# A change to a kernel

A Trainium2 kernel in raw Bass. Each change is traced through the code before it is run; then its result is given, and at the end why.

## The inputs

From the reference program:

~~~python
kernel_name = 'mk_flamingo_gated_d1_seqx_r4_68bb3c'
~~~

The reference program's inputs, by name, type and shape:

~~~text
x: float32 [16, 112, 512]
ctx_512: float32 [16, 375, 128]
g_xattn: float32 [1]
g_ffn: float32 [1]
L0_xattn_Wq: float32 [2048, 512]
L0_xattn_w_kc_q: float32 [16, 128, 384]
L0_xattn_w_kc_kv: float32 [16, 128, 128]
L0_xattn_W_qr: float32 [16, 384, 64]
L0_xattn_W_kr: float32 [16, 128, 64]
L0_xattn_Wo: float32 [512, 2048]
L0_ffn_gate_w: float32 [64, 512]
L0_ffn_gu_w: float32 [64, 256, 512]
L0_ffn_dp_w: float32 [64, 512, 128]
L0_ffn_sh_gate_w: float32 [128, 512]
L0_ffn_sh_up_w: float32 [128, 512]
L0_ffn_sh_down_w: float32 [512, 128]
L0_ffn_sh_gate1_w: float32 [1, 512]
~~~

## The kernel

This version passes the check below. Parts that the changes do not touch are left out, as marked.

~~~python
from contextlib import ExitStack
import numpy as np
import concourse.bass as bass
from concourse import mybir
F32 = mybir.dt.float32
F32R = mybir.dt.float32r
I32 = mybir.dt.int32
U32 = mybir.dt.uint32
ALU = mybir.AluOpType
ACT = mybir.ActivationFunctionType
AX_X = mybir.AxisListType.X
B, S, C = 16, 112, 512
L, D = 375, 128
H, K, Q, R = 16, 128, 384, 64
E, I, TOP = 64, 128, 8
# ... lines 16 to 23 stand in the diff
GT = GB * S
ROWS = H * S
RT = ROWS // P
TR = 96
MT = 3
CAP = TR * MT
# ... lines 30 to 34 left out
def rope_tables(length, dim):
    inv = (1.0 / np.float32(10000.0) ** (np.arange(0, dim, 2, dtype=np.float32) / np.float32(dim))).astype(np.float32)
    f = (np.arange(length, dtype=np.float32)[:, None] * inv[None, :]).astype(np.float32)
    sin = np.repeat(np.sin(f), 2, axis=-1).astype(np.float32)
    cos = np.repeat(np.cos(f), 2, axis=-1).astype(np.float32)
    return sin, cos
# ... lines 41 to 49 stand in the diff
    return {
        "c_cos_q": qt(cq), "c_sin_q": qt(sr), "c_cos_k": lt(ck), "c_sin_k": lt(skn),
        "c_ident": np.eye(P, dtype=np.float32),
        "c_before": tri,
        "c_ones": np.ones((S, P), np.float32),
        "c_expert": np.tile(np.arange(E, dtype=np.float32), (S, 1)),
        "c_token": np.ascontiguousarray(np.arange(B * S, dtype=np.float32).reshape(B, S).T),
        "c_minus_half": np.full((P, 1), -0.5, np.float32),
        "c_table": np.stack([B * S + np.arange(ENTRIES, dtype=np.float32) % CAP,
                             np.zeros(ENTRIES, np.float32)], axis=1),
        "c_expert_entries": np.tile(np.arange(E, dtype=np.float32) * CAP, (S, 1)),
# ... lines 61 to 68 stand in the diff
TURN_LAG, ATTEND_LAG = 4, 2
# ... lines 70 to 79 stand in the diff
NY = 2 * MT
GT_P, GT_R = STATIC // P, STATIC // TR
def between(g, slot):
# ... lines 83 to 99 stand in the diff
    g, t = n // (GB * RT), n % (GB * RT) + 2
    return "dve" if g == NG - 1 and HALF <= t else "pool"
# ... lines 102 to 116 left out
def build(nc, a, out):
    with ExitStack() as ctx:
        def kept(name, shape, dt=F32):
            return ctx.enter_context(nc.sbuf_tensor(name, shape, dt))
        def sem(name):
# ... lines 122 to 127 stand in the diff
        cos_q = kept("cos_q", [QW, QC, S])
        sin_q = kept("sin_q", [QW, QC, S])
        cos_k = kept("cos_k", [LP, LJ, D])
        sin_k = kept("sin_k", [LP, LJ, D])
        ident = kept("ident", [P, P])
        before = kept("before", [S, S])
        ones = kept("ones", [S, P])
        expert = kept("expert", [S, E])
# ... lines 136 to 148 left out
        wq = [sb(f"wq{i}", [P, CJ, K]) for i in range(NW)]
        wcq = [sb(f"wcq{i}", [K, Q]) for i in range(NW)]
        m_w = [sb(f"m_w{i}", [QW, QC, D]) for i in range(NW)]
        wq_s = [[sb(f"wq_s{i}{p}", [P, CJ, K], F32R) for p in "hl"] for i in range(2)]
        wcq_s = [[sb(f"wcq_s{i}{p}", [K, Q], F32R) for p in "hl"] for i in range(2)]
# ... lines 154 to 172 left out
        rank_sb = sb("rank_sb", [S, E])
        behind = sb("behind", [S, E])
        scratch_e = sb("scratch_e", [S, TOP, E])
        top = sb("top", [S, TOP])
        top_i = sb("top_i", [S, TOP], U32)
        pair = sb("pair", [S, 3, TOP])
# ... lines 179 to 190 left out
            q_sin = turn_sb("q_sin", [QW, QC, GT])
        prob = [sb(f"prob{i}", [P, L]) for i in range(NP)]
        prob_t = [[sb(f"prob_t{i}{p}", [LP, LJ, TB * P], F32R) for p in "hl"] for i in range(2)]
        with ExitStack() as fold:
# ... lines 195 to 199 left out
            folded = [fsb(f"folded{i}", [P, C]) for i in range(NF)]
# ... lines 201 to 228 left out
        s_fold_v, s_fold_a = sem("s_fold_v"), sem("s_fold_a")
        s_st = [sem(f"s_fold_st{i}") for i in range(NF)]
        s_wo = [sem(f"s_wo{i}") for i in range(NO)]
# ... lines 232 to 237 stand in the diff
        s_bn1, s_rs1, s_nm1 = sem("s_bn1"), sem("s_rs1"), sem("s_nm1")
        s_bn2, s_rs2, s_nm2 = sem("s_bn2"), sem("s_rs2"), sem("s_nm2")
        s_xt, s_xhi, s_xlow = sem("s_xt"), sem("s_xhi"), sem("s_xlow")
        s_wq_hi, s_wq_lo, s_wcq_hi, s_wcq_lo = sem("s_wq_hi"), sem("s_wq_lo"), sem("s_wcq_hi"), sem("s_wcq_lo")
        s_qp, s_hk_hi, s_hk_lo = sem("s_qp"), sem("s_hk_hi"), sem("s_hk_lo")
        s_ql, s_rope, s_radd = sem("s_ql"), sem("s_rope"), sem("s_radd")
# ... lines 244 to 250 left out
        s_x2tr, s_x2t, s_sh, s_sh_a, s_route = sem("s_x2tr"), sem("s_x2t"), sem("s_sh"), sem("s_sh_a"), sem("s_route")
# ... lines 252 to 287 left out
        def sync(sp):
            sp.dma_start(ident[:], a["c_ident"]).then_inc(s_first, 16)
            sp.dma_start(minus_half[:], a["c_minus_half"]).then_inc(s_first, 16)
            def load_x(b):
                if b >= NX:
# ... lines 293 to 307 stand in the diff
                    if n >= NW:
                        sp.wait_ge(s_qd, n - NW + 1)
                    sp.wait_ge(s_st[h % NF], 16 * (h // NF + 1))
                    sp.dma_start(m_w[n % NW][:], m_dram[h].rearrange("p (c d) -> p c d", d=D)).then_inc(s_mw_ld[n % NW], 16)
# ... lines 312 to 326 left out
            def finish(step, b):
                if step == "norm":
                    sp.wait_ge(s_nm2, b + 1)
                    sp.dma_start(xn2_dram[b * S:(b + 1) * S, :], xn2[:]).then_inc(s_xn2_st, 16)
                if step == "shared":
                    sp.wait_ge(s_route, NR * (b + 1))
                    sp.dma_start(out[b * S:(b + 1) * S, :], x_sb[b % NX][:]).then_inc(s_base_st[b % NX], 16)
# ... lines 334 to 339 left out
            for dst, src in ((cos_q, "c_cos_q"), (sin_q, "c_sin_q"), (cos_k, "c_cos_k"), (sin_k, "c_sin_k")):
                sp.dma_start(dst[:], a[src]).then_inc(s_const, 16)
# ... lines 342 to 345 left out
            for h in range(H):
                if h % 2:
# ... lines 348 to 354 stand in the diff
                load_wo(h)
# ... lines 356 to 359 left out
            for dst, src in ((before, "c_before"), (ones, "c_ones"), (expert, "c_expert"), (token, "c_token"),
                             (expert_entries, "c_expert_entries"), (expert_behind, "c_expert_behind"),
                             (token_w, "token_w"), (shared_out, "shared_out")):
                sp.dma_start(dst[:], a[src]).then_inc(s_late, 16)
            sp.dma_start(table, a["c_table"]).then_inc(s_zero, 16)
# ... lines 365 to 368 left out
                    load_v(p * H + h + NV)
# ... lines 370 to 378 stand in the diff
                        load_mw(g * H + h - 2 + NW)
                    for step, b in between(g, 2 * h + 1):
                        finish(step, b)
# ... lines 382 to 389 stand in the diff
                            load_x(b + GB)
# ... lines 391 to 397 left out
                sp.dma_start(w_dp[x % NE][:], a["w_dp"][x]).then_inc(s_ew[x % NE], 16)
# ... lines 399 to 410 stand in the diff
            for rows, m in ((rows_p, P), (rows_r, TR)):
                sp.dma_start(rows[:].rearrange("n g m w -> n g (m w)"),
                             table[0:STATIC, :].rearrange("(g n m) w -> n g (m w)", g=2, m=m)).then_inc(s_index, 16)
# ... lines 414 to 427 left out
        def tensor(pe):
            def products(out_ap, weights, moving, first, last):
                (wh, wl), (mh, ml) = weights, moving
                pe.matmul(out_ap, wh, mh, start=first, stop=False)
                pe.matmul(out_ap, wh, ml, start=False, stop=False)
                return pe.matmul(out_ap, wl, mh, start=False, stop=last)
# ... lines 434 to 444 left out
            def turn_context(b):
# ... lines 446 to 450 left out
                elif b == B - GB + 1:
                    pe.wait_ge(s_route, NR * (B - GB))
# ... lines 453 to 457 left out
                    m = pe.transpose(bank[7][:, j * LP:(j + 1) * LP], kv_full[:, j, :], ident[0:LP, 0:LP])
# ... lines 459 to 465 stand in the diff
                    pe.wait_ge(s_xlow, (g + 1) * GB)
                    if g == 0:
                        pe.wait_ge(s_fold_a, H)
                        pe.wait_ge(s_fold_v, H)
                    else:
                        pe.wait_ge(s_exp, g * GB * RT)
                for j in range(CJ):
                    m = products(bank[0][:, 0:GT], [w[:, j, :] for w in wq_s[n % 2]],
                                 [x[:, j, :, :].rearrange("p b s -> p (b s)") for x in xn_t], j == 0, j == CJ - 1)
# ... lines 475 to 499 stand in the diff
                if t == 0:
# ... lines 501 to 507 left out
            def turn_tile(b, t):
                n = b * RT + t
                bk = 3 + n % 2
# ... lines 511 to 519 left out
            def attend(g, b, blk):
                n, width = b * NBK + blk, min(TB, RT - TB * blk) * P
                bk = 5 + n % 2
# ... lines 523 to 559 left out
            def finish(step, b, bk):
                if step == "turn":
                    pe.wait_ge(s_nm2, b + 1)
                    if b % GB == 0 and b < B - GB:
                        pe.wait_ge(s_x2, b + GB)
                    elif b == B - 2:
                        pe.wait_ge(s_x2, B)
                    elif b == B - GB:
                        pe.wait_ge(s_kt_lo, B - 1)
                    elif b < B - 1:
                        pe.wait_ge(s_route, NR * b)
                    else:
                        pe.wait_ge(s_x2t, b)
                    for j in range(CJ):
                        m = pe.transpose(bank[7][:, j * S:(j + 1) * S], xn2[:, j * P:(j + 1) * P], ident[0:S, 0:S])
# ... lines 575 to 589 stand in the diff
            for b in range(GB):
                turn_x(b)
            pe.wait_ge(s_fold_qr, 32)
            for h in range(H):
                bk = h % 8
                if h >= 8:
                    if h % 2:
                        pe.wait_ge(s_fold_v, (h - 8) // 2 + 1)
# ... lines 598 to 606 left out
            for h in range(H):
                bk = h % 8
# ... lines 609 to 615 left out
            for g in range(NG):
# ... lines 617 to 629 left out
                for t in range(GB * RT + ALL_LAGS):
                    if t < GB * RT:
# ... lines 632 to 639 stand in the diff
                        b, blk = attend_at(t)
                        attend(g, g * GB + b, blk)
                    if t < GB * RT:
                        b, i = g * GB + t // RT, t % RT
                        if i == 7 and b + GB < B:
                            turn_x(b + GB)
# ... lines 646 to 653 stand in the diff
            pe.matmul(bank[7][0:S, 0:E], ones[:, 0:S], count[:], start=True, stop=True).then_inc(s_total, 1)
# ... lines 655 to 665 left out
            def turn(x):
                for n in tiles_for(x):
                    bk = n % 3
# ... lines 669 to 720 left out
        def vector(dve):
# ... lines 722 to 740 left out
            def rope_context(b):
                hd = D // 2
                high, low = kv_r[b % 2]
# ... lines 744 to 752 left out
                dve.tensor_tensor(kv_full[:], kv_full[:], kv_tmp[:], ALU.add).then_inc(s_krope, 1)
# ... lines 754 to 756 left out
                dve.tensor_copy(high[:], kv_full[:]).then_inc(s_krope, 1)
                dve.wait_ge(s_krope, 6 * b + 5)
                dve.tensor_tensor(low[:], kv_full[:], high[:], ALU.subtract).then_inc(s_krope, 1)
            def turn_context(b):
# ... lines 761 to 787 stand in the diff
                dve.tensor_tensor(q_t[1][:, :, h, :], bank[5][:, 0:GT].rearrange("p (b s) -> p b s", b=GB),
                                  q_t[0][:, :, h, :], ALU.subtract).then_inc(s_qd_lo, 1)
            def score_tile(n):
# ... lines 791 to 794 left out
                dve.tensor_reduce(row_max[:, i:i + 1], bank[n % 3][:, 0:L], AX_X, ALU.max, negate=True).then_inc(s_max, 1)
# ... lines 796 to 808 left out
            def split_low(b, t):
                n = b * RT + t
                high, low = (p[:, :, (t % TB) * P:(t % TB + 1) * P] for p in prob_t[(b * NBK + t // TB) % 2])
# ... lines 812 to 848 left out
            def choose(b):
                at, lg = NR * b, logit[:, 0:E]
# ... lines 851 to 868 left out
                dve.tensor_copy(entry[b % 2][:, :, 0], token[:, b:b + 1].to_broadcast([S, TOP])).then_inc(s_route, 1)
            def place(b):
                at, ranks = NR * b, bank[7][0:S, 0:E]
                dve.wait_ge(s_sh, 4 * b + 2)
                dve.tensor_tensor(rank_sb[:], ranks, expert_entries[:], ALU.add).then_inc(s_route, 1)
                dve.scalar_tensor_tensor(behind[:], ranks, float(CAP), expert_behind[:], ALU.is_ge, ALU.mult)\
                   .then_inc(s_route, 1)
                dve.wait_ge(s_route, at + R_RANKED)
# ... lines 877 to 886 stand in the diff
                if step == "norm":
                    st = ln_stats[b % GB]
                    if b:
                        dve.wait_ge(s_xn2_st, 16 * b)
                        dve.wait_ge(s_x2tr, b)
                    dve.wait_ge(s_rs2, 2 * (b + 1))
                    dve.tensor_scalar(xn2[:], x_sb[b % NX][:], st[:, 6:7], st[:, 0:1], ALU.subtract, ALU.mult)\
                       .then_inc(s_nm2, 1)
                if step in ("router", "router out"):
                    router_out(b, bk)
                if step == "choose":
                    choose(b)
                if step == "place":
                    place(b)
                if step == "shared":
                    dve.wait_ge(s_sh, 4 * (b + 1))
                    dve.tensor_scalar(small[:, 1:2], small[:, 0:1], 1.0, 0.5, ALU.add, ALU.mult).then_inc(s_route, 1)
                    dve.wait_ge(s_route, at + R_POS + 1)
                    dve.tensor_tensor(small[:, 2:3], small[:, 1:2], tanh_g[0:S, 1:2], ALU.mult).then_inc(s_route, 1)
                    dve.wait_ge(s_route, at + R_POS + 2)
                    dve.scalar_tensor_tensor(x_sb[b % NX][:], bank[bk][0:S, :], small[:, 2:3], x_sb[b % NX][:],
                                             ALU.mult, ALU.add).then_inc(s_route, 1)
# ... lines 909 to 920 left out
            for h in range(1, H, 2):
# ... lines 922 to 928 stand in the diff
                dve.wait_ge(s_st[n % NF], 16 * (n // NF))
                dve.tensor_copy(folded[n % NF][:], bank[h % 8][:]).then_inc(s_fold_v, 1)
            turn_context(0)
# ... lines 932 to 938 stand in the diff
                    for step, b in between(g, 2 * h):
                        finish(step, b, 6)
# ... lines 941 to 946 left out
                for t in range(GB * RT + ALL_LAGS):
# ... lines 948 to 950 left out
                    if t < GB * RT:
# ... lines 952 to 959 stand in the diff
# ... lines 960 to 963 left out
                    if t < GB * RT:
# ... lines 965 to 970 left out
                        if b + GB < B:
# ... lines 972 to 975 left out
# ... lines 976 to 983 stand in the diff
            dve.wait_ge(s_total, 1)
            dve.tensor_reduce(total[:, 0:1], bank[7][0:S, 0:E], AX_X, ALU.max).then_inc(s_rounds, 1)
# ... lines 986 to 989 left out
            dve.tensor_scalar(total[:, 2:3], total[:, 1:2], ROUND, -ROUND, ALU.add, ALU.add).then_inc(s_rounds, 1)
# ... lines 991 to 999 left out
            def turn(x):
                for n in tiles_for(x):
                    high, low = (t[:, :, n % NXG * P:(n % NXG + 1) * P] for t in xg_t)
# ... lines 1003 to 1005 left out
            def split_expert(x):
                high, low = w_gu_s[x % 2]
                dve.wait_ge(s_ws_a, 2 * x + 1)
                dve.tensor_tensor(low[:], w_gu[x % NE][:], high[:], ALU.subtract).then_inc(s_ws_v, 1)
                high, low = w_dp_s[x % 3]
# ... lines 1011 to 1054 left out
        def scalar(act):
            def turn_x(b):
                act.wait_ge(s_xt, b + 1)
                if b >= GB:
                    act.wait_ge(s_qp, b // GB * H)
                act.activation(xn_t[0][:, :, b % GB, :], bank[7][:, 0:CJ * S].rearrange("p (j s) -> p j s", j=CJ),
                               ACT.Copy).then_inc(s_xhi, 1)
            def turn_context(b):
                act.wait_ge(s_kt, b + 1)
                if b >= 2:
# ... lines 1065 to 1080 stand in the diff
                    act.wait_ge(s_ql, QC * (n - 1))
                act.activation(q_hk[n % 2][0][:], bank[0][:, 0:GT], ACT.Copy).then_inc(s_hk_hi, 1)
# ... lines 1083 to 1092 left out
            def exponentials(n):
# ... lines 1094 to 1098 left out
                act.activation(prob[i][:], bank[n % 3][:, 0:L], ACT.Exp, bias=row_max[:, i:i + 1],
                               accum_out=row_sum[:, i:i + 1]).then_inc(s_exp, 1)
# ... lines 1101 to 1132 left out
            def finish(step, b, bk):
                if step == "turn":
                    act.wait_ge(s_x2tr, b + 1)
                    if b:
                        act.wait_ge(s_sh, 4 * (b - 1) + 1)
                    act.activation(xn2_t[:], bank[7][:, 0:CJ * S].rearrange("p (j s) -> p j s", j=CJ), ACT.Copy)\
                       .then_inc(s_x2t, 1)
                if step in ("router", "router out"):
                    router_out(b, bk)
                if step == "choose":
# ... lines 1143 to 1149 stand in the diff
            act.dma_start(wkr[:], a["w_kr"]).then_inc(s_fold_qr, 16)
# ... lines 1151 to 1154 left out
            for h in range(0, H, 2):
# ... lines 1156 to 1162 stand in the diff
                    act.wait_ge(s_fold, n + 1)
                    act.wait_ge(s_st[n % NF], 16 * (n // NF))
                    act.activation(folded[n % NF][:], bank[h % 8][:], ACT.Copy).then_inc(s_fold_a, 1)
                    act.wait_ge(s_fold_a, (H + h) // 2 + 1)
                else:
                    act.wait_ge(s_fold_v, (H + h) // 2 + 1)
                act.dma_start(v_dram[h], folded[n % NF][:]).then_inc(s_st[n % NF], 16)
            turn_context(0)
            for g in range(NG):
# ... lines 1172 to 1185 left out
                for t in range(GB * RT + ALL_LAGS):
# ... lines 1187 to 1194 stand in the diff
                    if 0 <= t - TURN_LAG < GB * RT:
# ... lines 1196 to 1200 left out
                    if t < GB * RT:
                        b, i = g * GB + t // RT, t % RT
                        if i == 7 and b + GB < B:
                            turn_x(b + GB)
# ... lines 1205 to 1212 stand in the diff
            def turn(x):
                for n in tiles_for(x):
# ... lines 1215 to 1217 left out
                    act.activation(xg_t[0][:, :, n % NXG * P:(n % NXG + 1) * P],
                                   bank[n % 3][:].rearrange("p (j t) -> p j t", j=CJ), ACT.Copy).then_inc(s_et_a, 1)
# ... lines 1220 to 1253 left out
            def body(eng, r, x):
# ... lines 1255 to 1260 left out
                eng.activation(y_sb[0][:], bank[6][0:TR, :], ACT.Copy, scale=l_entry[:, 1:2]).then_inc(lp["y"], 1)
            behind_loop(act, body)
        def gpsimd(pool):
            def spread(st, s_bn, s_rs, b):
                pool.wait_ge(s_bn, 2 * (b + 1))
                pool.tensor_scalar(st[:, 0:1], st[:, 7:8], EPS, None, ALU.add).then_inc(s_rs, 1)
# ... lines 1267 to 1280 stand in the diff
                if SCALED[n][0] == "pool":
                    pool.wait_ge(s_inv, n + 1)
                    pool.tensor_scalar(prob[i][:], prob[i][:], row_inv[:, i:i + 1], None, ALU.mult)\
# ... lines 1284 to 1287 left out
            def finish(step, b):
                half = {"scatter low": range(TOP // 2), "scatter high": range(TOP // 2, TOP)}.get(step, ())
                for k in half:
                    if k % (TOP // 2) == 0:
                        pool.wait_ge(s_route, NR * b + R_POS)
                        pool.wait_ge(s_zero, 48)
                    pool.indirect_dma_start(table, bass.IndirectOffsetOnAxis(ap=pos_i[b % 2][:, k:k + 1], axis=0),
                                            entry[b % 2][:, k, :], None).then_inc(s_tab[b % 2], 16)
# ... lines 1296 to 1298 left out
            split_wq(0)
# ... lines 1300 to 1305 stand in the diff
                    for step, b in between(g, 2 * h):
                        finish(step, b)
                    for step, b in between(g, 2 * h + 1):
                        finish(step, b)
# ... lines 1310 to 1317 stand in the diff
                        b, i = g * GB + t // RT, t % RT
# ... lines 1319 to 1326 stand in the diff
            pool.wait_ge(s_index_v, 1)
# ... lines 1328 to 1334 left out
            def add(x):
# ... lines 1336 to 1374 left out
def lay_out(x, ctx_512, g_xattn, g_ffn, L0_xattn_Wq, L0_xattn_w_kc_q, L0_xattn_w_kc_kv, L0_xattn_W_qr, L0_xattn_W_kr,
            L0_xattn_Wo, L0_ffn_gate_w, L0_ffn_gu_w, L0_ffn_dp_w, L0_ffn_sh_gate_w, L0_ffn_sh_up_w, L0_ffn_sh_down_w,
            L0_ffn_sh_gate1_w):
    cut = lambda w: np.asarray(w).T.reshape(CJ, P, -1).transpose(1, 0, 2)
    arrays = {
        "x": np.asarray(x).reshape(B * S, C),
# ... lines 1381 to 1388 stand in the diff
        "token_w": cut(np.concatenate([np.asarray(w) for w in (L0_ffn_gate_w, L0_ffn_sh_gate1_w, L0_ffn_sh_gate_w,
                                                               L0_ffn_sh_up_w)])),
        "shared_out": np.asarray(L0_ffn_sh_down_w).T,
# ... lines 1392 to 1407 left out
~~~

## The check

Each version is built for the chip and then run in the instruction-level simulator with its race detector on. The run must end, and the outputs must be finite and agree with the reference within bounds. A version can fail by a data race, a semaphore race, a deadlock, NaN or inf, wrong values, a read of memory that it has not written, or a refusal by the build. The simulator fills memory that was never written with NaN and refuses most reads of bytes that still belong to an earlier tile.

## Change 1, to the kernel above

~~~diff
--- before.py
+++ after.py
@@ -16,8 +16,10 @@
 EPS = 1e-5
 P = 128
 CJ = C // P
-QC = 4
+QC = 3
 QW = Q // QC
+QH = Q // 2
+PERM = np.concatenate([np.arange(QW), QH + np.arange(QW), np.arange(QW, QH), QH + np.arange(QW, QH)])
 LJ, LP = 3, L // 3
 GB = 4
 NG = B // GB
@@ -41,9 +43,10 @@
 def shape_constants():
     sq, cq = rope_tables(S, Q)
     sk, ck = rope_tables(L, D)
-    half = Q // 2
-    sr = np.concatenate([-sq[:, :half], sq[:, half:]], axis=1)
+    sr = np.concatenate([-sq[:, :QH], sq[:, QH:]], axis=1)
     skn = np.concatenate([-sk[:, :D // 2], sk[:, D // 2:]], axis=1)
+    cq, sr = cq[:, PERM], sr[:, PERM]
+    sr[:, 2 * QW:] = np.concatenate([sr[:, -QW // 2:], sr[:, 2 * QW:-QW // 2]], axis=1)
     qt = lambda a: np.ascontiguousarray(a.T.reshape(QC, QW, S).transpose(1, 0, 2))
     lt = lambda a: np.ascontiguousarray(a.reshape(LJ, LP, D).transpose(1, 0, 2))
     tri = np.triu(np.ones((S, S), np.float32), 1)
@@ -61,8 +64,6 @@
         "c_expert_behind": np.tile(STATIC - CAP + np.arange(E, dtype=np.float32) * (ROUNDS * TR - CAP), (S, 1)),
         "c_pad_rows": np.zeros((CAP, C), np.float32),
     }
-ORDER = (0, 2, 1, 3)
-PLACE_OF = {c: i for i, c in enumerate(ORDER)}
 NQ = NG * H
 NBK = -(-RT // 4)
 TB = 4
@@ -70,10 +71,10 @@
 ALL_LAGS = TURN_LAG + ATTEND_LAG + 1
 HALF = GB // 2 * RT + ALL_LAGS
 PASSES = [tuple(range(g * GB, (g + 1) * GB)) for g in range(NG - 1)] + [(B - 4, B - 3), (B - 2, B - 1)]
-STEPS = ("norm", "turn", "router", "choose", "place", "shared", "scatter low", "scatter high")
-SLOTS = (1, 3, 5, 7, 7, 9, 9, 11)
-NR = 29
-R_LOGIT, R_VALUE, R_SHARED, R_MASK, R_SHIFT, R_RANKED, R_POS = 1, 2, 3, 7, 9, 15, 26
+STEPS = ("norm", "turn", "router", "choose", "rank", "place", "shared", "scatter low", "scatter high")
+SLOTS = (0, 1, 3, 4, 6, 7, 8, 9, 11)
+NR = 24
+R_LOGIT, R_VALUE, R_SHARED, R_MASK, R_SHIFT, R_RANKED, R_POS = 1, 2, 3, 7, 9, 15, 21
 NF, NO, NX, NW, NV, NP = 6, 4, 8, 2, 4, 4
 NE = 3
 NXG = RING * CAP // P
@@ -83,17 +84,14 @@
     if g == 0:
         return []
     return [(step, (g - 1) * GB + i) for i in range(GB) for at, step in zip(SLOTS, STEPS) if 8 * i + at == slot]
-def late_step(t):
-    n = (t - HALF) // 2
-    if t <= HALF or (t - HALF) % 2 == 0 or n >= 2 * len(STEPS):
-        return None
-    return STEPS[n % len(STEPS)], B - GB + n // len(STEPS)
-LATE_LEFT = [(STEPS[n % len(STEPS)], B - GB + n // len(STEPS))
-             for n in range((GB * RT + ALL_LAGS - HALF) // 2, 2 * len(STEPS))]
+LATE = {HALF + 2 + n * 3 // 2: (STEPS[n % len(STEPS)], B - GB + n // len(STEPS)) for n in range(2 * len(STEPS))}
 B1, B2 = B - 2, B - 1
-END = ([(s, B1, 6) for s in STEPS[:3]] + [(s, B2, 5) for s in STEPS[:2]] + [(s, B1, 6) for s in STEPS[3:6]]
-       + [("router in", B2, 5)] + [(s, B1, 6) for s in STEPS[6:]] + [("router out", B2, 5)]
+END = ([(s, B1, 6) for s in STEPS[:3]] + [(s, B2, 5) for s in STEPS[:2]] + [(s, B1, 6) for s in STEPS[3:7]]
+       + [("router in", B2, 5)] + [(s, B1, 6) for s in STEPS[7:]] + [("router out", B2, 5)]
        + [(s, B2, 5) for s in STEPS[3:]])
+ROPES = 7
+def rope_done(m):
+    return ROPES * (m // QC) + (2, 4, 7)[m % QC]
 def scaled_by(n):
     if n % 2 == 0:
         return "act"
@@ -122,6 +120,8 @@
             return ctx.enter_context(nc.semaphore(name))
         bank = [ctx.enter_context(nc.psum_tensor(f"bank{i}", [P, 512], F32)) for i in range(8)]
         m_dram = nc.dram_tensor("m_dram", [H, QW, QC * D], F32).ap()
+        wq_dram = nc.dram_tensor("wq_dram", [H, 2, P, CJ, K], F32).ap()
+        wcq_dram = nc.dram_tensor("wcq_dram", [H, 2, K, Q], F32).ap()
         v_dram = nc.dram_tensor("v_dram", [H, D, C], F32).ap()
         xn2_dram = nc.dram_tensor("xn2_dram", [B * S + CAP, C], F32).ap()
         table = nc.dram_tensor("table", [ENTRIES, 2], F32).ap()
@@ -232,6 +232,8 @@
         s_x = [sem(f"s_x{i}") for i in range(NX)]
         s_wq_ld = [sem(f"s_wq_ld{i}") for i in range(NW)]
         s_wcq_ld = [sem(f"s_wcq_ld{i}") for i in range(NW)]
+        s_wq_st, s_wcq_st = [[sem(f"s_w{n}_st{i}") for i in range(2)] for n in ("q", "cq")]
+        s_wq_in, s_wcq_in = [[sem(f"s_w{n}_in{i}") for i in range(2)] for n in ("q", "cq")]
         s_mw_ld = [sem(f"s_mw_ld{i}") for i in range(NW)]
         s_vl = [sem(f"s_vl{i}") for i in range(NV)]
         s_kv = sem("s_kv")
@@ -293,15 +295,43 @@
                     sp.wait_ge(s_base_st[b % NX], 16 * (b // NX))
                 sp.dma_start(x_sb[b % NX][:], a["x"][b * S:(b + 1) * S, :]).then_inc(s_x[b % NX], 16)
             def load_wq(n):
-                if n < NQ:
+                if n < H:
                     if n >= NW:
                         sp.wait_ge(s_wq_lo, n - NW + 1)
-                    sp.dma_start(wq[n % NW][:], a["w_q"][n % H]).then_inc(s_wq_ld[n % NW], 16)
+                    sp.dma_start(wq[n % NW][:], a["w_q"][n]).then_inc(s_wq_ld[n % NW], 16)
             def load_wcq(n):
-                if n < NQ:
+                if n < H:
                     if n >= NW:
                         sp.wait_ge(s_wcq_lo, n - NW + 1)
-                    sp.dma_start(wcq[n % NW][:], a["w_cq"][n % H]).then_inc(s_wcq_ld[n % NW], 16)
+                    sp.dma_start(wcq[n % NW][:], a["w_cq"][n]).then_inc(s_wcq_ld[n % NW], 16)
+            def store_wq(n):
+                if n < H:
+                    sp.wait_ge(s_wq_hi, n + 1)
+                    sp.wait_ge(s_wq_lo, n + 1)
+                    for p in range(2):
+                        sp.dma_start(wq_dram[n, p], wq_s[n % 2][p][:].bitcast(F32)).then_inc(s_wq_st[n % 2], 16)
+            def store_wcq(n):
+                if n < H:
+                    sp.wait_ge(s_wcq_hi, n + 1)
+                    sp.wait_ge(s_wcq_lo, n + 1)
+                    for p in range(2):
+                        sp.dma_start(wcq_dram[n, p], wcq_s[n % 2][p][:].bitcast(F32)).then_inc(s_wcq_st[n % 2], 16)
+            def reload_wq(n):
+                if H <= n < NQ:
+                    sp.wait_ge(s_qp, n - 1)
+                    if n == H:
+                        for i in range(2):
+                            sp.wait_ge(s_wq_st[i], 32 * H // 2)
+                    for p in range(2):
+                        sp.dma_start(wq_s[n % 2][p][:].bitcast(F32), wq_dram[n % H, p]).then_inc(s_wq_in[n % 2], 16)
+            def reload_wcq(n):
+                if H <= n < NQ:
+                    sp.wait_ge(s_ql, QC * (n - 1))
+                    if n == H:
+                        for i in range(2):
+                            sp.wait_ge(s_wcq_st[i], 32 * H // 2)
+                    for p in range(2):
+                        sp.dma_start(wcq_s[n % 2][p][:].bitcast(F32), wcq_dram[n % H, p]).then_inc(s_wcq_in[n % 2], 16)
             def load_mw(n):
                 if n < NQ:
                     h = n % H
@@ -348,7 +378,7 @@
                     sp.wait_ge(s_fold_v, h // 2 + 1)
                 else:
                     sp.wait_ge(s_fold_a, h // 2 + 1)
-                sp.dma_start(m_dram[h], folded[h % NF][0:QW, :]).then_inc(s_st[h % NF], 16)
+                sp.dma_start(m_dram[h], folded[h % NF][:, 0:QC * D]).then_inc(s_st[h % NF], 16)
             for n in range(NW):
                 load_mw(n)
             for h in range(NO, H):
@@ -370,9 +400,15 @@
             for g in range(NG):
                 for h in range(H + 2):
                     if h < H:
-                        if g * H + h + 1 < NQ:
-                            load_wq(g * H + h + 1 + NW)
-                        load_wcq(g * H + h + NW)
+                        n = g * H + h
+                        if h == 0 and g == 0:
+                            store_wq(0)
+                        store_wq(n + 1)
+                        load_wq(n + 1 + NW)
+                        reload_wq(n + 1)
+                        store_wcq(n)
+                        load_wcq(n + NW)
+                        reload_wcq(n + 1)
                     for step, b in between(g, 2 * h):
                         finish(step, b)
                     if h >= 2:
@@ -382,8 +418,8 @@
                 for t in range(GB * RT + ALL_LAGS):
                     if g == NG - 1 and t == HALF:
                         passes(NG - 1)
-                    if g == NG - 1 and late_step(t):
-                        finish(*late_step(t))
+                    if g == NG - 1 and LATE.get(t):
+                        finish(*LATE.get(t))
                     if t < GB * RT:
                         b, i = g * GB + t // RT, t % RT
                         if i == 0 and b + GB < B:
@@ -399,12 +435,10 @@
             sp.wait_ge(s_qp, NQ)
             sp.wait_ge(s_ql, QC * NQ)
             sp.wait_ge(s_qd, NQ)
-            sp.wait_ge(s_wq_lo, NQ)
-            sp.wait_ge(s_wcq_lo, NQ)
+            sp.wait_ge(s_wq_lo, H)
+            sp.wait_ge(s_wcq_lo, H)
             for x in range(NE):
                 load_expert(x)
-            for step, b in LATE_LEFT:
-                finish(step, b)
             for step, b, _ in END:
                 finish(step, b)
             wait_attention_over(sp)
@@ -459,7 +493,11 @@
                 m.then_inc(s_kt, 1)
             def project(g, h):
                 n = g * H + h
-                pe.wait_ge(s_wq_lo, n + 1)
+                if g:
+                    pe.wait_ge(s_wq_in[n % 2], 32 * ((n - H) // 2 + 1))
+                else:
+                    pe.wait_ge(s_wq_hi, n + 1)
+                    pe.wait_ge(s_wq_lo, n + 1)
                 if h:
                     pe.wait_ge(s_hk_lo, n)
                 else:
@@ -475,25 +513,30 @@
                 m.then_inc(s_qp, 1)
             def latent(g, h):
                 n = g * H + h
-                pe.wait_ge(s_wcq_lo, n + 1)
+                if g:
+                    pe.wait_ge(s_wcq_in[n % 2], 32 * ((n - H) // 2 + 1))
+                else:
+                    pe.wait_ge(s_wcq_hi, n + 1)
+                    pe.wait_ge(s_wcq_lo, n + 1)
                 pe.wait_ge(s_hk_lo, n + 1)
                 if h == 0 and g:
                     pe.wait_ge(s_pt_lo, g * GB * RT)
                     pe.wait_ge(s_x2, g * GB)
-                for i, c in enumerate(ORDER):
-                    if h:
-                        pe.wait_ge(s_rope, 8 * (n - 1) + 2 * (i + 1))
-                    products(bank[1 + c][0:QW, 0:GT], [w[:, c * QW:(c + 1) * QW] for w in wcq_s[n % 2]],
+                for c in range(QC):
+                    m = QC * n + c
+                    if m >= 4:
+                        pe.wait_ge(s_rope, rope_done(m - 4))
+                    products(bank[1 + m % 4][0:QW, 0:GT], [w[:, c * QW:(c + 1) * QW] for w in wcq_s[n % 2]],
                              [x[:] for x in q_hk[h % 2]], True, True).then_inc(s_ql, 1)
             def to_context(g, h):
                 n = g * H + h
                 pe.wait_ge(s_mw_ld[n % NW], 16 * (n // NW + 1))
                 if h:
                     pe.wait_ge(s_qd_lo, n)
-                for i, c in enumerate(ORDER):
-                    pe.wait_ge(s_radd, QC * n + i + 1)
+                for c in range(QC):
+                    pe.wait_ge(s_radd, QC * n + c + 1)
                     m = pe.matmul(bank[5][:, 0:GT], m_w[n % NW][:, c, :], q_rope[h % 2][:, c, :],
-                                  start=(i == 0), stop=(i == QC - 1))
+                                  start=(c == 0), stop=(c == QC - 1))
                 m.then_inc(s_qd, 1)
             def score_tile(g, b, t):
                 n = b * RT + t
@@ -575,15 +618,16 @@
                     m.then_inc(s_x2tr, 1)
                 if step in ("router", "router in"):
                     router_in(b, bk)
-                if step == "choose":
+                if step == "rank":
                     pe.wait_ge(s_route, NR * b + R_MASK)
                     if b == B - 2:
                         pe.wait_ge(s_x2t, B)
                     pe.matmul(bank[7][0:S, 0:E], before[:], mask[:], start=True, stop=False)
                     pe.matmul(bank[7][0:S, 0:E], ones[:, 0:S], count[:], start=False, stop=True).then_inc(s_sh, 1)
-                if step == "shared":
+                if step == ("place" if bk == 7 else "rank"):
                     pe.wait_ge(s_route, NR * b + (R_RANKED if bk == 7 else R_SHARED))
                     pe.transpose(bank[bk][:, 0:S], sh_w[:], ident[0:S, 0:S]).then_inc(s_sh, 1)
+                if step == "place":
                     pe.wait_ge(s_sh_a, 4 * (b + 1))
                     pe.matmul(bank[bk][0:S, :], sh_wt[:], shared_out[:], start=True, stop=True).then_inc(s_sh, 1)
             pe.wait_ge(s_first, 32)
@@ -632,8 +676,8 @@
                         score_tile(g, g * GB + t // RT, t % RT)
                     if g == NG - 1 and t == HALF:
                         project_out(NG - 1)
-                    if g == NG - 1 and late_step(t):
-                        finish(*late_step(t), 7)
+                    if g == NG - 1 and LATE.get(t):
+                        finish(*LATE.get(t), 7)
                     if 0 <= t - TURN_LAG < GB * RT:
                         turn_tile(g * GB + (t - TURN_LAG) // RT, (t - TURN_LAG) % RT)
                     if attend_at(t):
@@ -646,8 +690,6 @@
                         if i == 11 and b + 1 < B:
                             turn_context(b + 1)
                 project_out(g if g < NG - 1 else NG)
-            for step, b in LATE_LEFT:
-                finish(step, b, 7)
             for step, b, bk in END:
                 finish(step, b, bk)
             wait_attention_over(pe)
@@ -761,27 +803,27 @@
                 high, low = kv_t[b % 2]
                 dve.wait_ge(s_kt_hi, b + 1)
                 dve.tensor_tensor(low[:, 0:L], bank[7][:, 0:L], high[:, 0:L], ALU.subtract).then_inc(s_kt_lo, 1)
-            def split_wcq(n):
-                high, low = wcq_s[n % 2]
-                dve.wait_ge(s_wcq_hi, n + 1)
-                dve.tensor_tensor(low[:], wcq[n % NW][:], high[:], ALU.subtract).then_inc(s_wcq_lo, 1)
             def project(n):
                 high, low = q_hk[n % 2]
                 dve.wait_ge(s_hk_hi, n + 1)
                 dve.tensor_tensor(low[:], bank[0][:, 0:GT], high[:], ALU.subtract).then_inc(s_hk_lo, 1)
             def latent(n):
-                for i, c in enumerate(ORDER):
-                    other = (c + QC // 2) % QC
-                    dve.wait_ge(s_ql, QC * n + i + 1)
+                rope, half = q_rope[n % 2], QW // 2
+                for c in range(QC):
+                    m = QC * n + c
+                    other = (1, 0, 2)[c]
+                    dve.wait_ge(s_ql, m + 1)
                     if n >= 2:
                         dve.wait_ge(s_qd, n - 1)
                     if n >= 1:
-                        dve.wait_ge(s_radd, QC * (n - 1) + PLACE_OF[other] + 1)
-                    src = bank[1 + c][0:QW, 0:GT].rearrange("p (b s) -> p b s", b=GB)
-                    for dst, tab, to in ((q_rope[n % 2], cos_q, c), (q_sin, sin_q, other)):
-                        dve.tensor_tensor(dst[:, to, :].rearrange("p (b s) -> p b s", b=GB), src,
-                                          tab[:, to, :].unsqueeze(1).to_broadcast([QW, GB, S]), ALU.mult)\
-                           .then_inc(s_rope, 1)
+                        dve.wait_ge(s_radd, QC * (n - 1) + other + 1)
+                    src = bank[1 + m % 4][:, 0:GT].rearrange("p (b s) -> p b s", b=GB)
+                    dve.tensor_tensor(rope[:, c, :].rearrange("p (b s) -> p b s", b=GB), src,
+                                      cos_q[:, c, :].unsqueeze(1).to_broadcast([QW, GB, S]), ALU.mult).then_inc(s_rope, 1)
+                    for at, to, size in ((0, 0, QW),) if c < 2 else ((0, half, half), (half, 0, half)):
+                        table = sin_q[at:at + size, other, :].unsqueeze(1).to_broadcast([size, GB, S])
+                        dve.tensor_tensor(q_sin[to:to + size, other, :].rearrange("p (b s) -> p b s", b=GB),
+                                          src[at:at + size], table, ALU.mult).then_inc(s_rope, 1)
             def to_context(n):
                 h = n % H
                 dve.wait_ge(s_qd_hi, n + 1)
@@ -877,10 +919,15 @@
                 dve.tensor_tensor(rank_sb[:], rank_sb[:], behind[:], ALU.add).then_inc(s_route, 1)
                 dve.wait_ge(s_route, at + 16)
                 dve.tensor_tensor(count[:], count[:], mask[:], ALU.add).then_inc(s_route, 1)
-                for k in range(TOP):
-                    dve.scalar_tensor_tensor(scratch_e[:, k, :], expert[:], pair[:, 0, k:k + 1], rank_sb[:], ALU.is_equal,
-                                             ALU.mult, accum_out=pair[:, 2, k:k + 1]).then_inc(s_route, 1)
-                dve.wait_ge(s_route, at + 25)
+                each = [S, TOP, E]
+                dve.tensor_tensor(scratch_e[:], expert[:].unsqueeze(1).to_broadcast(each),
+                                  pair[:, 0, :].unsqueeze(2).to_broadcast(each), ALU.is_equal).then_inc(s_route, 1)
+                dve.wait_ge(s_route, at + 18)
+                dve.tensor_tensor(scratch_e[:], scratch_e[:], rank_sb[:].unsqueeze(1).to_broadcast(each), ALU.mult)\
+                   .then_inc(s_route, 1)
+                dve.wait_ge(s_route, at + 19)
+                dve.tensor_reduce(pair[:, 2, :], scratch_e[:], AX_X, ALU.add).then_inc(s_route, 1)
+                dve.wait_ge(s_route, at + 20)
                 dve.tensor_copy(pos_i[b % 2][:], pair[:, 2, :]).then_inc(s_route, 1)
             def finish(step, b, bk):
                 at = NR * b
@@ -922,7 +969,7 @@
                 dve.wait_ge(s_fold, h + 1)
                 if h >= NF:
                     dve.wait_ge(s_st[h % NF], 16 * (h // NF))
-                dve.tensor_copy(folded[h % NF][0:QW, :], bank[h % 8][0:QW, :]).then_inc(s_fold_v, 1)
+                dve.tensor_copy(folded[h % NF][:, 0:QC * D], bank[h % 8][:, 0:QC * D]).then_inc(s_fold_v, 1)
             for h in range(1, H, 2):
                 n = H + h
                 dve.wait_ge(s_fold, n + 1)
@@ -932,7 +979,6 @@
             for g in range(NG):
                 for h in range(H + 2):
                     if h < H:
-                        split_wcq(g * H + h)
                         project(g * H + h)
                     if 1 <= h <= H:
                         latent(g * H + h - 1)
@@ -952,8 +998,8 @@
                         score_tile(n)
                     if g == NG - 1 and t == HALF:
                         project_out(NG - 1)
-                    if g == NG - 1 and late_step(t):
-                        finish(*late_step(t), 7)
+                    if g == NG - 1 and LATE.get(t):
+                        finish(*LATE.get(t), 7)
                     if attend_at(t - 1):
                         b, blk = attend_at(t - 1)
                         keep_context(g * GB + b, blk)
@@ -976,8 +1022,6 @@
                             if i == 7:
                                 turn_x(b + GB)
                 project_out(g if g < NG - 1 else NG)
-            for step, b in LATE_LEFT:
-                finish(step, b, 7)
             for step, b, bk in END:
                 finish(step, b, bk)
             wait_attention_over(dve)
@@ -1065,16 +1109,19 @@
                     act.wait_ge(s_score, RT * (b - 1))
                 act.activation(kv_t[b % 2][0][:, 0:L], bank[7][:, 0:L], ACT.Copy).then_inc(s_kt_hi, 1)
             def split_wq(n):
-                if n < NQ:
+                if n < H:
                     act.wait_ge(s_wq_ld[n % NW], 16 * (n // NW + 1))
                     if n >= 2:
                         act.wait_ge(s_qp, n - 1)
+                        act.wait_ge(s_wq_st[n % 2], 32 * (n // 2))
                     act.activation(wq_s[n % 2][0][:], wq[n % NW][:], ACT.Copy).then_inc(s_wq_hi, 1)
             def split_wcq(n):
-                act.wait_ge(s_wcq_ld[n % NW], 16 * (n // NW + 1))
-                if n >= 2:
-                    act.wait_ge(s_ql, QC * (n - 1))
-                act.activation(wcq_s[n % 2][0][:], wcq[n % NW][:], ACT.Copy).then_inc(s_wcq_hi, 1)
+                if n < H:
+                    act.wait_ge(s_wcq_ld[n % NW], 16 * (n // NW + 1))
+                    if n >= 2:
+                        act.wait_ge(s_ql, QC * (n - 1))
+                        act.wait_ge(s_wcq_st[n % 2], 32 * (n // 2))
+                    act.activation(wcq_s[n % 2][0][:], wcq[n % NW][:], ACT.Copy).then_inc(s_wcq_hi, 1)
             def project(n):
                 act.wait_ge(s_qp, n + 1)
                 if n >= 2:
@@ -1143,7 +1190,7 @@
                     act.wait_ge(s_route, NR * b + R_SHIFT)
                     act.activation(pair[:, 1, :], top[:], ACT.Exp, bias=small[:, 3:4], accum_out=small[:, 4:5])\
                        .then_inc(s_sh_a, 1)
-                if step == "shared":
+                if step == ("place" if bk == 7 else "rank"):
                     act.wait_ge(s_sh, 4 * b + 3)
                     act.activation(sh_wt[:], bank[bk][:, 0:S], ACT.Copy).then_inc(s_sh_a, 1)
             act.dma_start(wqr[:], a["w_qr"]).then_inc(s_fold_qr, 16)
@@ -1156,7 +1203,7 @@
                 act.wait_ge(s_fold, h + 1)
                 if h >= NF:
                     act.wait_ge(s_st[h % NF], 16 * (h // NF))
-                act.activation(folded[h % NF][0:QW, :], bank[h % 8][0:QW, :], ACT.Copy).then_inc(s_fold_a, 1)
+                act.activation(folded[h % NF][:, 0:QC * D], bank[h % 8][:, 0:QC * D], ACT.Copy).then_inc(s_fold_a, 1)
             for h in range(H):
                 n = H + h
                 if h % 2 == 0:
@@ -1187,8 +1234,8 @@
                     n = g * GB * RT + t
                     if g == NG - 1 and t == HALF:
                         project_out(NG - 1)
-                    if g == NG - 1 and late_step(t):
-                        finish(*late_step(t), 7)
+                    if g == NG - 1 and LATE.get(t):
+                        finish(*LATE.get(t), 7)
                     if attend_at(t - 1):
                         b, blk = attend_at(t - 1)
                         keep_context(g * GB + b, blk)
@@ -1205,8 +1252,6 @@
                         if i == 11 and b + 1 < B:
                             turn_context(b + 1)
                 project_out(g if g < NG - 1 else NG)
-            for step, b in LATE_LEFT:
-                finish(step, b, 7)
             for step, b, bk in END:
                 finish(step, b, bk)
             wait_attention_over(act)
@@ -1267,14 +1312,19 @@
                 pool.wait_ge(s_rs, 2 * b + 1)
                 pool.tensor_tensor(st[:, 0:1], st[:, 0:1], minus_half[0:S, :], ALU.pow).then_inc(s_rs, 1)
             def split_wq(n):
-                if n < NQ:
+                if n < H:
                     high, low = wq_s[n % 2]
                     pool.wait_ge(s_wq_hi, n + 1)
                     pool.tensor_tensor(low[:], wq[n % NW][:], high[:], ALU.subtract).then_inc(s_wq_lo, 1)
+            def split_wcq(n):
+                if n < H:
+                    high, low = wcq_s[n % 2]
+                    pool.wait_ge(s_wcq_hi, n + 1)
+                    pool.tensor_tensor(low[:], wcq[n % NW][:], high[:], ALU.subtract).then_inc(s_wcq_lo, 1)
             def latent(n):
                 o = q_rope[n % 2]
-                for i, c in enumerate(ORDER):
-                    pool.wait_ge(s_rope, 8 * n + (4 if i < 2 else 8))
+                for c in range(QC):
+                    pool.wait_ge(s_rope, ROPES * n + (4, 4, 7)[c])
                     pool.tensor_tensor(o[:, c, :], o[:, c, :], q_sin[:, c, :], ALU.add).then_inc(s_radd, 1)
             def normalise(n):
                 i = n % NP
@@ -1300,6 +1350,7 @@
             for g in range(NG):
                 for h in range(H + 2):
                     if h < H:
+                        split_wcq(g * H + h)
                         split_wq(g * H + h + 1)
                     if 1 <= h <= H:
                         latent(g * H + h - 1)
@@ -1310,8 +1361,8 @@
                 for t in range(GB * RT + ALL_LAGS):
                     if g == NG - 1 and t == HALF:
                         project_out(NG - 1)
-                    if g == NG - 1 and late_step(t):
-                        finish(*late_step(t))
+                    if g == NG - 1 and LATE.get(t):
+                        finish(*LATE.get(t))
                     if 0 <= t - 2 < GB * RT:
                         normalise(g * GB * RT + t - 2)
                     if t < GB * RT:
@@ -1319,8 +1370,6 @@
                         if i == 2 and b + GB < B:
                             spread(ln_stats[GB], s_bn1, s_rs1, b + GB)
                 project_out(g if g < NG - 1 else NG)
-            for step, b in LATE_LEFT:
-                finish(step, b)
             for step, b, _ in END:
                 finish(step, b)
             wait_attention_over(pool)
@@ -1381,8 +1430,8 @@
         "ctx": np.asarray(ctx_512),
         "g_xattn": np.asarray(g_xattn), "g_ffn": np.asarray(g_ffn),
         "w_q": np.asarray(L0_xattn_Wq).reshape(H, K, CJ, P).transpose(0, 3, 2, 1),
-        "w_cq": np.asarray(L0_xattn_w_kc_q),
-        "w_qr": np.asarray(L0_xattn_W_qr).transpose(2, 0, 1),
+        "w_cq": np.asarray(L0_xattn_w_kc_q)[:, :, PERM],
+        "w_qr": np.asarray(L0_xattn_W_qr).transpose(2, 0, 1)[:, :, PERM],
         "w_kr": np.asarray(L0_xattn_W_kr).transpose(2, 0, 1),
         "w_kv": np.asarray(L0_xattn_w_kc_kv).transpose(1, 0, 2),
         "w_o": np.asarray(L0_xattn_Wo).reshape(C, H, K).transpose(1, 2, 0),
~~~

### Trace

**Step 1. The diff in order.**
- Constants: QC 4→3, so QW is 128. QH=192, and PERM reorders Q.
- Tables: cq and sr are permuted, and the halves of the last sr chunk are swapped.
- ORDER is gone. STEPS gains "rank", with new SLOTS; NR is 24 and R_POS is 21. LATE replaces late_step and LATE_LEFT, END is re-sliced, and rope_done is added.
- New DRAM `wq_dram` and `wcq_dram`, with semaphores `s_wq_st`, `s_wcq_st`, `s_wq_in`, `s_wcq_in`.
- SP: loads for 16 heads only, stores of the splits, reloads for later groups; the fold store takes 384 columns.
- PE: project and latent waits, banks 1+m%4, to_context order, "rank" and "place" steps.
- DVE: split_wcq removed; latent and place rewritten; fold copies 128 partitions.
- ACT: split guards, store waits, sh_wt copy moved.
- Pool: split_wcq added, latent waits of 4, 4, 7.
- Host: w_cq and w_qr permuted.

**Step 2. Does the rotation stay right?** PERM gives chunk 0 = 0..127, chunk 1 = 192..319, chunk 2 = 128..191 then 320..383. The partner of i is i+192, so chunks 0 and 1 pair, and chunk 2 pairs its own halves. DVE uses `other = (1, 0, 2)[c]`. For c=2 it multiplies src[0:64] by sin_q[0:64,2] into q_sin[64:128,2]. That needs the sine of the destination stored at rows 0:64. `-QW // 2` is -64, so the concatenation puts columns 320:384 before 256:320, which is that swap. The right side is a fresh array, so nothing aliases. Signs were set before the permutation. w_cq and w_qr carry the same PERM on Q. The rotation holds.

**Step 3. Are the half operations legal?** src is PSUM at partition 64 or 0, the table is SBUF at the same start, and the output is at the other start with 64 partitions. Only one tensor input is in PSUM, and only one is in SBUF, so the Trainium skill's VectorE rules on a second PSUM input and on two SBUF inputs in different quadrants are both met. The name `table` in that loop is local to DVE's latent.

**Step 4. s_rope.** Head n gives c0: 1, 2; c1: 3, 4; c2: 5, 6, 7. rope_done gives 2, 4, 7 for bank release. Pool's c=0 needs q_sin[0], written by c=1, at count 4; c=1 needs q_sin[1], also by 4; c=2 needs 7. Overwriting q_sin[other] waits `s_radd, QC * (n - 1) + other + 1`. q_rope reuse waits `s_qd, n - 1`. These match.

**Step 5. Banks.** m=0..3 take banks 1..4 fresh. m=4 takes bank 1 after rope_done(0)=2. m=47 (last of g=0) takes bank 4 after rope_done(43)=7·14+4. m=48 takes bank 1 after rope_done(44); scores and turns on banks 0..4 are released by s_exp and `s_pt_lo, g * GB * RT`. No bank is overwritten early. The m<4 case follows the s_fold_a and s_fold_v waits at project h=0.

**Step 6. Store and split of weights.** Each store is two DMAs, adding 32. ACT at n=2 waits s_wq_st[0]≥32 (store 0), n=3 waits s_wq_st[1]≥32, and n=15 waits 32·7. Could the store of n itself fill that count? It waits s_wq_hi n+1, which follows this wait. Pool's low write follows s_wq_hi, so it inherits the store wait. wcq has the same form.

**Step 7. Reloads.** reload_wq(16) runs at n=15: s_qp≥15 means heads 0..14 are projected, so slot 0 is free; both stores reach 256. reload_wcq(16) waits s_ql≥45 and comes after store_wcq(15). PE waits 32·((16-16)//2+1)=32, and for n=18 waits 64. reload 18 needs s_qp≥17, so head 16 has consumed its count first and increments do not mix. For n=63, slot 1 needs 32·24=768, from 24 reloads. DRAM reads follow complete stores; the skill's DMA page asks for the full completion count, and this has it.

**Step 8. Does SP lock the pipeline?** At iteration n, SP waits for project(n-1) and latent(n-1). The latter's rope chain needs only to_context(n-3), whose m_w was loaded in iteration n-3. store_wq(n+1) needs ACT and Pool splits, which need s_qp≥n. Pool split_wcq(n) needs ACT, which needs latent(n-2); Pool's additions for n-2 were done one iteration earlier. No cycle appears. The ACT loop order in 1172-1185 is not printed.

**Step 9. F32R tiles filled by DMA.** Both sides are F32 through `.bitcast(F32)`, so HWDGE makes no cast. The bits were already rounded at the splits. Whether the builder objects to an fp32r operand last written by a DMA is not stated in the Trainium skill. This stays a residual risk.

**Step 10. Route counts.** Through `count` is 17. is_equal 18, multiply 19, reduce 20, copy 21=R_POS; shared adds 22, 23, 24=NR. Waits at 18, 19, 20 precede each consumer. Broadcast shapes are [112,8,64]. One nonzero term per row makes the sum exact.

**Step 11. The "rank" split.** Per batch, s_sh is router 1, rank 2, transpose 3, shared matmul 4. With bank 7 (LATE), the transpose is in "place" and waits R_RANKED=15, after both reads of ranks. DVE reaches its own place at the same t, after PE's rank. With bank 6 or 5, the transpose waits R_SHARED, and ACT copies at "rank", after its own choose. END takes STEPS[3:7] = choose, rank, place, shared, then scatters.

**Step 12. Slots and LATE.** Slots reach 24+11=35, inside 2·17+1. In slot 8, shared(b) precedes norm(b+1); turn(b+1) at 9 waits NR·b. RT=14, so HALF=35; keys run 37..62, all distinct, and the loop ends at 62. turn(12) is at 38, turn_context(15) at 39 and router at 40, the old positions. turn(13) at 52 waits s_route 24·13, met by shared at 46.

**Step 13. Fold and space.** Banks hold 128×384 and m_dram is [128,384]; the copies cover both. The fold matmuls (598-606) are not printed. Per-partition sizes shrink: cos_q 1792→1344 B, m_w 2048→1536 B. SP's final s_qp and s_ql waits cover every reloaded read.

**Step 14. Forecast.** No fault follows from the printed lines. The riskiest new access is the reload into wq_s while PE may still read it, closed by `sp.wait_ge(s_qp, n - 1)`; the residual doubt is a builder view of step 9. A pass is expected.

Verdict before the run: it passes the check (chance of passing: 77 in 100).

### Result

The version passed the check. It also gave the right result on a Trainium2 chip.

## Why change 1 passed

A near version failed with a semaphore race:

~~~text
SemaphoreRace: Activation (I-17559) waits for semaphore $133 s_wq_st >= 32, which can be met by SP (I-156) (incremented it to 16), SP (I-157) (incremented it to 32) and also by SP (I-160) (incremented it to 48), SP (I-161) (incremented it to 64): on hardware the wait may pass after either.
~~~

From that version to this one (the hunks that bear on the fault; 11 others are left out):

~~~diff
--- before.py
+++ after.py
@@ -239,5 +233,5 @@
         s_wq_ld = [sem(f"s_wq_ld{i}") for i in range(NW)]
         s_wcq_ld = [sem(f"s_wcq_ld{i}") for i in range(NW)]
-        s_wq_st, s_wcq_st = sem("s_wq_st"), sem("s_wcq_st")
+        s_wq_st, s_wcq_st = [[sem(f"s_w{n}_st{i}") for i in range(2)] for n in ("q", "cq")]
         s_wq_in, s_wcq_in = [[sem(f"s_w{n}_in{i}") for i in range(2)] for n in ("q", "cq")]
         s_mw_ld = [sem(f"s_mw_ld{i}") for i in range(NW)]
@@ -316,5 +310,5 @@
                     sp.wait_ge(s_wq_lo, n + 1)
                     for p in range(2):
-                        sp.dma_start(wq_dram[n, p], wq_s[n % 2][p][:].bitcast(F32)).then_inc(s_wq_st, 16)
+                        sp.dma_start(wq_dram[n, p], wq_s[n % 2][p][:].bitcast(F32)).then_inc(s_wq_st[n % 2], 16)
             def store_wcq(n):
                 if n < H:
@@ -322,10 +316,11 @@
                     sp.wait_ge(s_wcq_lo, n + 1)
                     for p in range(2):
-                        sp.dma_start(wcq_dram[n, p], wcq_s[n % 2][p][:].bitcast(F32)).then_inc(s_wcq_st, 16)
+                        sp.dma_start(wcq_dram[n, p], wcq_s[n % 2][p][:].bitcast(F32)).then_inc(s_wcq_st[n % 2], 16)
             def reload_wq(n):
                 if H <= n < NQ:
                     sp.wait_ge(s_qp, n - 1)
                     if n == H:
-                        sp.wait_ge(s_wq_st, 32 * H)
+                        for i in range(2):
+                            sp.wait_ge(s_wq_st[i], 32 * H // 2)
                     for p in range(2):
                         sp.dma_start(wq_s[n % 2][p][:].bitcast(F32), wq_dram[n % H, p]).then_inc(s_wq_in[n % 2], 16)
@@ -334,5 +329,6 @@
                     sp.wait_ge(s_ql, QC * (n - 1))
                     if n == H:
-                        sp.wait_ge(s_wcq_st, 32 * H)
+                        for i in range(2):
+                            sp.wait_ge(s_wcq_st[i], 32 * H // 2)
                     for p in range(2):
                         sp.dma_start(wcq_s[n % 2][p][:].bitcast(F32), wcq_dram[n % H, p]).then_inc(s_wcq_in[n % 2], 16)
@@ -1124,5 +1114,5 @@
                     if n >= 2:
                         act.wait_ge(s_qp, n - 1)
-                        act.wait_ge(s_wq_st, 32 * (n - 1))
+                        act.wait_ge(s_wq_st[n % 2], 32 * (n // 2))
                     act.activation(wq_s[n % 2][0][:], wq[n % NW][:], ACT.Copy).then_inc(s_wq_hi, 1)
             def split_wcq(n):
@@ -1131,5 +1121,5 @@
                     if n >= 2:
                         act.wait_ge(s_ql, QC * (n - 1))
-                        act.wait_ge(s_wcq_st, 32 * (n - 1))
+                        act.wait_ge(s_wcq_st[n % 2], 32 * (n // 2))
                     act.activation(wcq_s[n % 2][0][:], wcq[n % NW][:], ACT.Copy).then_inc(s_wcq_hi, 1)
             def project(n):
~~~

The likeliest place to break was ACT's overwrite of `wq_s[n % 2][0]` while SP's store DMAs of head n-2 still read that slot. `act.wait_ge(s_wq_st[n % 2], 32 * (n // 2))` guards it, and each count has one source. At n=2 it needs 32 on semaphore 0. Only the two DMAs of store 0 can give that, because `store_wq(2)` waits `s_wq_hi` 3, which ACT raises after this wait. Store 1 counts on semaphore 1.

The near version kept one `s_wq_st` and waited `32 * (n - 1)`. SP runs `store_wq(0)` and `store_wq(1)` with no wait for store completion between them. The message shows a wait for 32 that I-156 and I-157 (likely store 0) or I-160 and I-161 (likely store 1) can meet. The Trainium skill's DMA page gives the rule: DMA completions are not ordered, and two in flight on one semaphore can fill each other's count, so each in-flight slot needs its own semaphore. `wcq` had the same form and got the same split. For the reload, `for i in range(2)` with `32 * H // 2` = 256 waits for all 32 stores of each kind. A corrupted slot on a chip is not run.

The trace in hindsight. The forecast was right. Step 6 decided it: it took the counts per parity and showed that the store of n cannot fill the wait of n. It did not spell out that the store of n-1 counts on the other semaphore, which is the near version's fault.

Step 8 is false at "rope chain needs only to_context(n-3)". PE's latent(n-1) waits at most for rope of head n-2, and DVE's `s_qd` wait there is n-3, which covers to_context up to n-4. The need is weaker, so the conclusion stands.

Step 12 is off by one at "turn(b+1) at 9 waits NR·b". `pe.wait_ge(s_route, NR * b)` in turn(b) makes turn(b+1) wait for NR·(b+1), which shared(b) in slot 8 completes. The step's own 24·13 for turn(13) uses the right form, so its conclusion stands.

Step 8 also rested on left-out ACT and PE loop order, and step 13 on unprinted fold matmuls. Step 9's doubt about F32R tiles filled by DMA is settled: the build accepted them, and the chip result was right.

To carry over. When a change adds DMA stores from a two-slot buffer and a wait before slot reuse, check whether a later store, already issued to the other slot, can fill the same count. Counting each slot on its own semaphore, with the next store of that slot issued only after the wait, closes it.
